# A change to a kernel

A Trainium2 kernel in raw Bass. Each change is traced through the code before it is run; then its result is given, and at the end why.

## The inputs

From the reference program:

~~~python
kernel_name = 'mk_seq_preln_d1_jaxref_r4_826e3a'
_drawn_inputs = setup_inputs
def setup_inputs(seed: int=0):
    np.random.seed(seed)
    _w = jnp.asarray
    def _L0_attn_setup():
        import jax, jax.numpy as jnp
        import numpy as np
        import math
        B, N, E, D = (4, 2048, 256, 64)
        key = jax.random.key(seed)
        kx, kq, kk, kv, ko = jax.random.split(key, 5)
        x = jax.random.normal(kx, (B, N, E), dtype=jnp.float32)
        wq = jnp.sign(jax.random.normal(kq, (D, E), dtype=jnp.float32)) / math.sqrt(E)
        wk = jnp.sign(jax.random.normal(kk, (D, E), dtype=jnp.float32)) / math.sqrt(E)
        wv = jnp.sign(jax.random.normal(kv, (D, E), dtype=jnp.float32)) / math.sqrt(E)
        wo = jnp.sign(jax.random.normal(ko, (E, D), dtype=jnp.float32)) / math.sqrt(D)
        return {'x': x, 'wq': wq, 'wk': wk, 'wv': wv, 'wo': wo}
    _L0_attn_in = _L0_attn_setup()
    def _L0_ffn_setup():
        import jax, jax.numpy as jnp
        import numpy as np
        import math
        BETA = 0.9
        THRESHOLD = 1.0
        NUM_STEPS = 5
        ALPHA = 2.0
        @jax.custom_vjp
        def spike_fn(u):
            return (u > 0).astype(u.dtype)
        def _spike_fwd(u):
            return (spike_fn(u), u)
        def _spike_bwd(u, g):
            s = jnp.pi / 2.0 * ALPHA * u
            return (g * (ALPHA / 2.0) / (1.0 + s * s),)
        spike_fn.defvjp(_spike_fwd, _spike_bwd)
        key = jax.random.key(seed)
        k1, k2, k3 = jax.random.split(key, 3)
        n_embd = 256
        x = jax.random.normal(k1, (4, 512, n_embd), dtype=jnp.float32)
        W_fc = jax.random.normal(k2, (4 * n_embd, n_embd), dtype=jnp.float32) / math.sqrt(n_embd)
        W_proj = jax.random.normal(k3, (n_embd, 4 * n_embd), dtype=jnp.float32) / math.sqrt(4 * n_embd)
        return {'x': x, 'W_fc': W_fc, 'W_proj': W_proj}
    _L0_ffn_in = _L0_ffn_setup()
    _d = {'L0_attn_x': _L0_attn_in['x'], 'L0_attn_wq': _L0_attn_in['wq'], 'L0_attn_wk': _L0_attn_in['wk'], 'L0_attn_wv': _L0_attn_in['wv'], 'L0_attn_wo': _L0_attn_in['wo'], 'L0_ffn_W_fc': _L0_ffn_in['W_fc'], 'L0_ffn_W_proj': _L0_ffn_in['W_proj']}
    _x0 = _d['L0_attn_x']
    _d['L0_attn_x'] = jax.random.normal(jax.random.fold_in(jax.random.key(seed), 1), (8, 1024, 256), dtype=_x0.dtype)
    del _x0
    return _d
def setup_inputs(seed=0):
    import zlib
    import numpy as np
    out = dict(_drawn_inputs(seed))
    spreads = {}
    factors = {}
    for name, (base, spread) in spreads.items():
        noise = np.random.default_rng([zlib.crc32(name.encode()), seed]).standard_normal(out[name].shape)
        drawn = base * np.exp(spread * noise) if base else spread * noise
        out[name] = jnp.asarray(drawn.astype(out[name].dtype))
    for name, factor in factors.items():
        out[name] = (out[name] * factor).astype(out[name].dtype)
    return out
~~~

## The kernel

This version passes the check below. Parts that the changes do not touch are left out, as marked.

~~~python
import concourse.bass as bass
from concourse import mybir
from contextlib import ExitStack
import math
import numpy as np
BATCHES, SEQ, EMB, HEAD, HID = 8, 1024, 256, 64, 1024
P = 128
GROUP = 512
TILES = GROUP // P
GROUPS = BATCHES * SEQ // GROUP
PER_BATCH = SEQ // GROUP
EC = EMB // P
FC = HID // P
GE = TILES * EMB
RING = 4
EPS = 1e-5
ATT_SCALE = math.sqrt(3.0 / HEAD)
BETA, THRESHOLD, NUM_STEPS = 0.9, 1.0, 5
# ... lines 19 to 39 left out
def build(nc, x, w_kv, w_qq, w_o, w_up, w_down, out):
# ... lines 41 to 46 left out
    with ExitStack() as ctx:
# ... lines 48 to 51 left out
        def sem(name):
            return ctx.enter_context(nc.semaphore(name))
# ... lines 54 to 56 left out
        wkv_h, wkv_l = (sb(f"wkv_{s}", [P, EC, 2 * HEAD], f32r) for s in "hl")
        wq_hl = sb("wq_hl", [P, EC, 2, HEAD], f32r)
        wup_h, wup_l = (sb(f"wup_{s}", [P, EC, HID], f32r) for s in "hl")
        wdn_h, wdn_l = (sb(f"wdn_{s}", [P, FC, EMB], f32r) for s in "hl")
        ident = sb("ident", [P, P])
        centre = sb("centre", [P, P])
        minus_mean = sb("minus_mean", [P, P])
        xs = sb("xs", [P, RING, GE])
        x1 = sb("x1", [P, RING, GE])
        turned = sb("turned", [P, GE])
        xT_h, xT_l = (sb(f"xT_{s}", [P, 2, EC, GROUP], f32r) for s in "hl")
        x2T_h, x2T_l = (sb(f"x2T_{s}", [P, 2, EC, GROUP], f32r) for s in "hl")
        qT = sb("qT", [P, 2, GROUP], f32r)
        kvT = sb("kvT", [P, GROUP])
        kv_scaled = sb("kv_scaled", [P, GROUP])
        x_block = sb("x_block", [P, EC * GROUP])
        kv = sb("kv", [P, TILES, 2, 2, HEAD], f32r)
# ... lines 74 to 78 left out
        hid_h, hid_l = (sb(f"hid_{s}", [P, 2, FC, GROUP], f32r) for s in "hl")
        wup_raw = hid[:, :, :].rearrange("p s n -> p (s n)")
# ... lines 81 to 87 left out
        rstd1 = sb("rstd1", [P, RING, TILES])
        theta = sb("theta", [P, NUM_STEPS])
        bound = sb("bound", [P, RING, TILES, NUM_STEPS])
        neg_half = sb("neg_half", [P, TILES])
        hid_ps = [bank(f"hid_ps{n}") for n in range(2)]
        y_ps = [bank(f"y_ps{n}") for n in range(2)]
        work_ps = [bank(f"work_ps{n}") for n in range(2)]
        kv_ps = bank("kv_ps")
# ... lines 96 to 103 stand in the diff
            return isinstance(r, int) and n < 3
        def turn_banks(n):
            return (work_ps, hid_ps, y_ps)[n]
        def x_turned(r, n, k):
            if by_matmul(r, n):
                return turn_banks(n)[k][:, :]
            return turned[:, k * GROUP:(k + 1) * GROUP]
        def x1_by_matmul(n):
            return n < 2
        def x1_turned(n, k):
            if x1_by_matmul(n):
                return (y_ps, work_ps)[n][k][:, :].rearrange("p (t n) -> p t n", t=TILES)
            return turned[:, :].rearrange("p (t k n) -> p k t n", t=TILES, k=EC)[:, k, :, :]
        def q_bank(r, n):
            return {0: work_ps[1], 2: y_ps[1]}.get(n, work_ps[0]) if isinstance(r, int) else work_ps[0]
        def kv_bank(r, n):
            return {1: y_ps[0]}.get(n, kv_ps) if isinstance(r, int) else kv_ps
        last_banks = work_ps + hid_ps
        LAST_ON_POOL, LAST_ON_DVE = 1, (0, 2, 3)
        last_cnt = relu[:, 0, 0:EMB]
        last_gt = hid[:, :, :].rearrange("p s n -> p (s n)")[:, 0:NUM_STEPS * EMB].rearrange("p (l n) -> p l n", l=NUM_STEPS)
        first_pair_loaded = sem("first_pair_loaded")
        x_block_loaded = sem("x_block_loaded")
        x_turn, first_x_turn = sem("x_turn"), sem("first_x_turn")
        x_loaded = [sem(f"x_loaded{n}") for n in range(RING)]
        x1_free = [sem(f"x1_free{n}") for n in range(RING)]
        w_loaded = {n: sem(f"w_loaded_{n}") for n in ("kv", "qq", "o", "up", "down")}
        ident_zero, ident_ready, half_ready = sem("ident_zero"), sem("ident_ready"), sem("half_ready")
        minus_mean_ready, centre_ready = sem("minus_mean_ready"), sem("centre_ready")
# ... lines 133 to 139 stand in the diff
        moments_ready = sem("moments_ready")
        aggregated = [sem(f"moments{n}_aggregated") for n in (1, 2)]
        rstd_ready = sem("rstd_ready")
        theta_ready, bound_ready = sem("theta_ready"), sem("bound_ready")
        x1_turn, first_x1_turn = sem("x1_turn"), sem("first_x1_turn")
        x1_blocks_written, x1_blocks_back = sem("x1_blocks_written"), sem("x1_blocks_back")
        xT_high, xT_ready = sem("xT_high"), sem("xT_ready")
# ... lines 147 to 152 stand in the diff
        att_done, x1_ready = sem("att_done"), sem("x1_ready")
        up_done, relu_done, hid_done = sem("up_done"), sem("relu_done"), sem("hid_done")
        hid_high, hid_ready = sem("hid_high"), sem("hid_ready")
        y_done, count_step, out_ready = sem("y_done"), sem("count_step"), sem("out_ready")
        last_y_done, last_step = sem("last_y_done"), sem("last_step")
        last_over, last_scaled, last_pool_step = sem("last_over"), sem("last_scaled"), sem("last_pool_step")
        y_free = sem("y_free")
# ... lines 160 to 162 left out
        def upto(r, n, per=1, plus=0):
            return counted(r, per * n + plus, per * UNROLL)
# ... lines 165 to 173 left out
        def there(r, n):
            return not isinstance(r, int) or 0 <= n < GROUPS
        def is_first(r, i):
            return isinstance(r, int) and i == 0
# ... lines 178 to 252 left out
        def _(pool):
# ... lines 254 to 263 left out
            nc.gpsimd.tensor_tensor(centre[:, :], ident[:, :], minus_mean[:, :], ALU.add).then_inc(centre_ready, 1)
            pool.wait_ge(half_ready, 1)
            def inverse_deviation(r, n):
                pool.wait_ge(moments_ready, upto(r, n + 1))
# ... lines 268 to 274 stand in the diff
                nc.gpsimd.tensor_tensor(low, src, high.bitcast(f32), ALU.subtract).then_inc(kv_ready, 1)
            def low_half_of_weights(out_high, raw, high, low, ready, h):
                pool.wait_ge(out_high, h + 1)
                chunks = slice(h * high.shape[1] // 2, (h + 1) * high.shape[1] // 2)
                nc.gpsimd.tensor_tensor(low[:, chunks, :], raw.rearrange("p (k n) -> p k n", k=low.shape[1])[:, chunks, :],
                                        high[:, chunks, :].bitcast(f32), ALU.subtract).then_inc(ready, 1)
            def x_low_half(r, n):
                for k in range(EC):
                    pool.wait_ge(xT_high, upto(r, n, EC, k + 1))
                    last = nc.gpsimd.tensor_tensor(xT_l[:, n % 2, k, :], x_turned(r, n, k),
                                                   xT_h[:, n % 2, k, :].bitcast(f32), ALU.subtract)
                last.then_inc(xT_ready, 1)
            def low_half(r, i, c):
                pool.wait_ge(hid_high, upto(r, i, FC, c + 1))
                nc.gpsimd.tensor_tensor(hid_l[:, i % 2, c, :], hid[:, c % 4, :], hid_h[:, i % 2, c, :].bitcast(f32),
                                        ALU.subtract).then_inc(hid_ready, 1)
            def step(r, i):
# ... lines 292 to 299 stand in the diff
                        x_low_half(r, i + 3)
                    if there(r, i):
                        low_half(r, i, c)
            def last_spikes_of_one_tile():
                t = LAST_ON_POOL
                mine = x1[:, (GROUPS - 1) % RING, t * EMB:(t + 1) * EMB]
# ... lines 306 to 310 left out
                nc.gpsimd.tensor_tensor(over[:, 0, :], over[:, 0, :], over[:, 1, :], ALU.add)\
                    .then_inc(last_pool_step, 1)
                pool.wait_ge(last_pool_step, 2)
                nc.gpsimd.tensor_tensor(over[:, 0, :], over[:, 0, :], over[:, 4, :], ALU.add)\
# ... lines 315 to 323 stand in the diff
        @block.scalar
        def _(act):
            def high_half_of_kv():
                act.wait_ge(wkv_centred, 1)
                nc.scalar.activation(wkv_h[:, :, :], small_centred(0), ACT.Copy).then_inc(wkv_high, 1)
# ... lines 329 to 331 left out
            def half_of_columns(loaded, raw, high, out_high, h):
                act.wait_ge(loaded, 16)
                chunks = slice(h * high.shape[1] // 2, (h + 1) * high.shape[1] // 2)
                nc.scalar.activation(high[:, chunks, :], raw.rearrange("p (k n) -> p k n", k=high.shape[1])[:, chunks, :],
                                     ACT.Copy).then_inc(out_high, 1)
            def rectify(r, i, c):
                act.wait_ge(up_done, upto(r, i, FC, c + 1))
                if there(r, i - 1) or c > 1:
                    act.wait_ge(hid_done, upto(r, i, FC, c - 1))
# ... lines 341 to 346 stand in the diff
            def high_half(r, i, c):
                act.wait_ge(hid_done, upto(r, i, FC, c + 1))
# ... lines 349 to 357 stand in the diff
                    act.wait_ge(energy_done, upto(r, n))
                src = kv_scaled[:, :].rearrange("p (a d) -> p a d", d=HEAD)
                dst = kv[:, :, :, 0, :].rearrange("p t s d -> p (t s) d")
                nc.scalar.activation(dst, src, ACT.Copy).then_inc(kv_high, 1)
            def q_high_half(r, n):
                act.wait_ge(q_done, upto(r, n + 1))
                if there(r, n - 2):
                    act.wait_ge(att_done, upto(r, n - 1))
                nc.scalar.activation(qT[0:HEAD, n % 2, :], q_bank(r, n)[0:HEAD, :], ACT.Copy).then_inc(q_high, 1)
            def energy_first_half(r, n):
                act.wait_ge(energy_done, upto(r, n + 1))
                if there(r, n - PER_BATCH):
                    act.wait_ge(energy_ready, upto_batches(r, n - 1))
                nc.scalar.activation(energy_half[:, :], e_ps[:, 0:HEAD], ACT.Copy, scale=ATT_SCALE)\
                    .then_inc(energy_out, 1)
            def eo_high_half(r, n):
                act.wait_ge(eo_done, upto_batches(r, n + 1))
                if there(r, n - 2):
                    act.wait_ge(att_done, upto(r, n - 1))
                nc.scalar.activation(eo_h[:, :], e_ps[:, 0:EMB], ACT.Copy).then_inc(eo_high, 1)
# ... lines 378 to 386 left out
            def x2T_high_half(r, n):
                if x1_by_matmul(n):
                    act.wait_ge(first_x1_turn, n + 1)
                else:
                    act.wait_ge(x1_turn, n - 1)
                if there(r, n - 2):
                    act.wait_ge(up_done, upto(r, n - 1, FC))
                for k in range(EC):
                    nc.scalar.activation(x2T_h[:, n % 2, k, :].rearrange("p (t n) -> p t n", t=TILES), x1_turned(n, k), ACT.Copy)\
                        .then_inc(x2T_high, 1)
# ... lines 397 to 403 stand in the diff
                    if c:
                        high_half(0, 0, c - 1)
# ... lines 406 to 422 left out
            def step(r, i):
# ... lines 424 to 426 left out
                for c in range(FC):
# ... lines 428 to 445 left out
                    if c == 6 and there(r, i + 1):
                        x2T_high_half(r, i + 1)
                if there(r, i):
                    high_half(r, i, FC - 1)
            high_half_of_kv()
            high_half_of_q()
# ... lines 452 to 470 stand in the diff
            act.wait_ge(hid_ready, GROUPS * FC)
            for level in range(NUM_STEPS):
                nc.scalar.activation(last_gt[:, level, :], last_banks[LAST_ON_POOL][:, 0:EMB], ACT.Sign, scale=-1.0,
                                     bias=bound[:, (GROUPS - 1) % RING, LAST_ON_POOL, level:level + 1]).then_inc(last_over, 1)
            act.wait_ge(last_over, NUM_STEPS)
            nc.scalar.activation(last_gt, last_gt, ACT.Relu, scale=-1.0).then_inc(last_over, 1)
# ... lines 477 to 479 left out
        def _(dve):
            def as_f32(half):
                return half.bitcast(f32)
# ... lines 483 to 485 left out
            def low_half_of_kv():
                dve.wait_ge(wkv_high, 1)
                nc.vector.tensor_tensor(wkv_l[:, :, :], small_centred(0), as_f32(wkv_h[:, :, :]), ALU.subtract).then_inc(wkv_ready, 1)
            def low_half_of_q():
# ... lines 490 to 512 stand in the diff
                nc.vector.tensor_tensor(low, src, as_f32(high), ALU.subtract).then_inc(kv_ready, 1)
            def moments(n, which):
                if which:
                    b = 2
                    if n:
                        dve.wait_ge(bound_ready, n)
                else:
                    b = n % 2
                    if n >= 2:
                        dve.wait_ge(rstd_ready, n - 1)
                for t in range(TILES):
                    if t == TILES // 2 and n == 0 and which == 0:
                        dve.wait_ge(x_loaded[0], 16)
                    last = nc.vector.bn_stats(stat[b][:, t, :], (xs, x1)[which][:, n % RING, t * EMB:(t + 1) * EMB])
                last.then_inc(stats_done[which], 1)
                dve.wait_ge(stats_done[which], n + 1)
                nc.vector.memset(credit[:, 1 + RING + which:2 + RING + which], 0.0)
                for t in range(TILES):
                    last = nc.vector.bn_aggr(mv[b][:, t, :], stat[b][:, t, :])
                last.then_inc(aggregated[which], 1)
                dve.wait_ge(aggregated[which], n + 1)
                if which:
                    if n == 0:
                        dve.wait_ge(theta_ready, NUM_STEPS)
                    nc.vector.scalar_tensor_tensor(
                        bound[:, n % RING, :, :], mv[b][:, :, 1:2].broadcast_to([P, TILES, NUM_STEPS]), EPS,
                        theta[:, :].unsqueeze(1).broadcast_to([P, TILES, NUM_STEPS]), ALU.add, ALU.mult).then_inc(bound_ready, 1)
                else:
                    nc.vector.tensor_scalar(ve[b][:, :], mv[b][:, :, 1], EPS, None, ALU.add).then_inc(moments_ready, 1)
            def turn_x1(n):
                dve.wait_ge(x1_blocks_back, 16 * (n - 1))
                dve.wait_ge(xT_ready, min(n + 3, GROUPS))
                if n >= GROUPS - 2:
                    dve.wait_ge(x2T_ready, n)
                nc.vector.transpose(turned[:, :], x_block[:, :]).then_inc(x1_turn, 1)
            def residual(r, n):
                dve.wait_ge(att_done, upto(r, n + 1))
                dve.wait_ge(x1_free[n % RING], upto_slot(r, n))
                for t in range(TILES):
                    cols = slice(t * EMB, (t + 1) * EMB)
# ... lines 553 to 558 stand in the diff
                for k in range(EC):
                    dve.wait_ge(xT_high, upto(r, n, EC, k + 1))
                    last = nc.vector.tensor_tensor(xT_l[:, n % 2, k, :], x_turned(r, n, k),
                                                   as_f32(xT_h[:, n % 2, k, :]), ALU.subtract)
                last.then_inc(xT_ready, 1)
            def x2T_low_half(r, n):
                for k in range(EC):
                    dve.wait_ge(x2T_high, upto(r, n, EC, k + 1))
                    low, high = (half[:, n % 2, k, :].rearrange("p (t n) -> p t n", t=TILES) for half in (x2T_l, x2T_h))
                    last = nc.vector.tensor_tensor(low, x1_turned(n, k), as_f32(high), ALU.subtract)
                last.then_inc(x2T_ready, 1)
            def turn_blocks(n):
# ... lines 571 to 586 stand in the diff
            def energy_sum(r, n):
                dve.wait_ge(energy_out, upto_batches(r, n + 1))
                if there(r, n - PER_BATCH):
                    dve.wait_ge(eo_done, upto_batches(r, n - 1))
                for twice in range(2):
                    last = nc.vector.scalar_tensor_tensor(energy[:, twice, :], e_ps[:, HEAD:P], ATT_SCALE,
                                                          energy_half[:, :], ALU.mult, ALU.add)
                last.then_inc(energy_ready, 1)
            def eo_low_half(r, n):
                dve.wait_ge(eo_high, upto_batches(r, n + 1))
                nc.vector.tensor_tensor(eo_l[:, :], e_ps[:, 0:EMB], as_f32(eo_h[:, :]), ALU.subtract)\
                    .then_inc(eo_ready, 1)
            PAIR_OPS = 2 * (NUM_STEPS + 1)
            COUNTED = PAIR_OPS - 2
            def spikes(r, n, pair, ops):
                def limit(level):
                    return bound[:, n % RING, 2 * pair + a, level:level + 1]
                for o in ops:
# ... lines 605 to 607 left out
                    cols = slice((2 * pair + a) * EMB, (2 * pair + a + 1) * EMB)
# ... lines 609 to 643 left out
            def first_moments(r, n):
                if isinstance(r, int) and n == 0:
                    dve.wait_ge(first_pair_loaded, 16)
                else:
                    dve.wait_ge(x_loaded[n % RING], upto_slot(r, n))
                moments(n, 0)
            def first_step():
                turn_blocks(3)
                xT_low_half(0, 2)
# ... lines 653 to 666 stand in the diff
                    return
                if there(r, i - 2):
                    spikes(r, i - 2, 1, range(0, PAIR_OPS // 2))
                if there(r, i + 2):
                    q_low_half(r, i + 2)
# ... lines 672 to 691 left out
                if there(r, i + 3):
                    kv_scale(r, i + 3)
                if there(r, i + 1) and not x1_by_matmul(i + 1):
                    turn_x1(i + 1)
                if there(r, i + 1):
                    x2T_low_half(r, i + 1)
                if there(r, i - 1):
# ... lines 699 to 722 stand in the diff
            mm = nc.tensor.matmul
            pe.wait_ge(ident_ready, 1)
            def three(dst, a, b, start, stop):
                mm(dst, a[0], b[0], start=start, stop=False)
                mm(dst, a[0], b[1], start=False, stop=False)
                return mm(dst, a[1], b[0], start=False, stop=stop)
            def keep_warm(rounds, idle=y_ps[1]):
                with pe.Fori(0, rounds) as _:
                    for _ in range(UNROLL):
                        nc.tensor.transpose(idle[:, 0:P], ident[:, :], ident[:, :])
            def turn_first(r, n):
                if n == 2:
                    pe.wait_ge(x2T_ready, 1)
                for t in range(TILES):
# ... lines 737 to 740 left out
                    for k in range(EC):
                        at = t * EMB + k * P
                        last = nc.tensor.transpose(turn_banks(n)[k][:, t * P:(t + 1) * P], xs[:, n, at:at + P], ident[:, :])
                last.then_inc(first_x_turn, 1)
            def centre_weights(loaded, raw, which, done):
                pe.wait_ge(loaded, 16)
                w = raw.rearrange("p (k n) -> p k n", k=EC)
                for k in range(EC):
                    for j in range(EC):
                        last = mm(small_centred(which)[:, k, :], (centre if j == k else minus_mean)[:, :], w[:, j, :],
# ... lines 751 to 786 stand in the diff
                last.then_inc(kvT_done, 1)
            def turn_kv(r, n):
# ... lines 789 to 795 stand in the diff
                    pe.wait_ge(xT_ready, n + 1)
                    pe.wait_ge(wq_ready, 1)
                else:
                    pe.wait_ge(x1_ready, n - 1)
                    if n == 3:
                        pe.wait_ge(x2T_ready, 2)
                both = [wq_hl[:, k, :, :].rearrange("p s d -> p (s d)") for k in range(EC)]
                mm(q_bank(r, n)[:, :], both[0], xT_h[:, n % 2, 0, :], start=True, stop=False)
                for k in range(EC):
                    mm(q_bank(r, n)[0:HEAD, :], wq_hl[:, k, 0, :], xT_l[:, n % 2, k, :], start=False, stop=False)
                last = mm(q_bank(r, n)[:, :], both[1], xT_h[:, n % 2, 1, :], start=False, stop=True)
                last.then_inc(q_done, 1)
            def energy_sum(r, n):
                pe.wait_ge(kv_ready, upto(r, n + 1))
                if not closes_batch(n):
# ... lines 811 to 817 stand in the diff
            def energy_times_wo(r, n):
                pe.wait_ge(energy_ready, upto_batches(r, n + 1))
                if isinstance(r, int) and n == PER_BATCH - 1:
                    pe.wait_ge(w_loaded["o"], 16)
                mm(e_ps[:, 0:EMB], energy[:, :, :].rearrange("p t d -> p (t d)"), wo2[:, :],
# ... lines 823 to 829 stand in the diff
                    mm(dst, q, eo_h[:, :], start=True, stop=False)
                    last = mm(dst, q, eo_l[:, :], start=False, stop=True)
                last.then_inc(att_done, 1)
            def project_up(r, i, c):
                if c == 0:
                    pe.wait_ge(x2T_ready, upto(r, i + 1))
                if c % (FC // 2) == 0 and i == 0:
                    pe.wait_ge(wup_ready, 2 + 4 * c // FC)
                if there(r, i - 1) or c > 1:
                    pe.wait_ge(relu_done, upto(r, i, FC, c - 1))
                for k in range(EC):
                    cols = slice(c * P, (c + 1) * P)
                    last = three(hid_ps[c % 2][:, :], (wup_h[:, k, cols], wup_l[:, k, cols]),
                                 (x2T_h[:, i % 2, k, :], x2T_l[:, i % 2, k, :]), k == 0, k == EC - 1)
                last.then_inc(up_done, 1)
            def project_down(r, n, c):
                t, half = c // 2, c % 2
# ... lines 847 to 852 left out
                dst = y_ps[t // 2][:, (t % 2) * EMB:(t % 2 + 1) * EMB]
                cols = slice(t * P, (t + 1) * P)
                for f in range(half * FC // 2, (half + 1) * FC // 2):
                    last = three(dst, (hid_h[:, n % 2, f, cols], hid_l[:, n % 2, f, cols]),
# ... lines 857 to 859 left out
            def last_project_down(t, halves):
                cols = slice(t * P, (t + 1) * P)
                for half in halves:
                    pe.wait_ge(hid_ready, (GROUPS - 1) * FC + (half + 1) * FC // 2)
                    for f in range(half * FC // 2, (half + 1) * FC // 2):
                        last = three(last_banks[t][:, 0:EMB], (hid_h[:, (GROUPS - 1) % 2, f, cols],
                                                               hid_l[:, (GROUPS - 1) % 2, f, cols]),
                                     (wdn_h[:, f, :], wdn_l[:, f, :]), f == 0, f == FC - 1)
# ... lines 868 to 875 stand in the diff
                        attend(0, 1)
                    if c == 2:
                        project_kv(0, 2)
                    if c == 3:
                        project_q(0, 2)
# ... lines 881 to 916 left out
            keep_warm(4)
            pe.wait_ge(centre_ready, 1)
            centre_weights(w_loaded["kv"], wkv_raw, 0, wkv_centred)
            centre_weights(w_loaded["qq"], wqq_raw, 1, wq_centred)
# ... lines 921 to 946 stand in the diff
    from concourse.bass_utils import run_bass_kernel_spmd
    def chunks(w):
        rows, n = w.shape
        return np.ascontiguousarray(w.reshape(rows // P, P, n).transpose(1, 0, 2).reshape(P, -1))
# ... lines 951 to 967 left out
~~~

## The check

Each version is built for the chip and then run in the instruction-level simulator with its race detector on. The run must end, and the outputs must be finite and agree with the reference within bounds. A version can fail by a data race, a semaphore race, a deadlock, NaN or inf, wrong values, a read of memory that it has not written, or a refusal by the build. The simulator fills memory that was never written with NaN and refuses most reads of bytes that still belong to an earlier tile.

## Change 1, to the kernel above

~~~diff
--- before.py
+++ after.py
@@ -96,8 +96,18 @@
         e_ps = bank("e_ps")
         def small_centred(which):
             return (y_ps[0], e_ps)[which][:, 0:2 * EC * HEAD].rearrange("p (k n) -> p k n", k=EC)
-        def up_block(b):
-            return (hid_ps[0], hid_ps[1], kv_ps, e_ps)[b][:, :]
+        def up_mean(h):
+            return (hid_ps[0], kv_ps)[h][:, :]
+        def up_sum(h):
+            return x1[:, 1, h * HID // 2:(h + 1) * HID // 2]
+        def kvT_of(n):
+            return turned[:, 0:GROUP] if n == 1 else kvT[:, :]
+        def kv_scaled_of(n):
+            return turned[:, GROUP:2 * GROUP] if n == 1 else kv_scaled[:, :]
+        def kv_of(n):
+            if n == 1:
+                return hid_h[:, 1, 0:2, :].rearrange("p c n -> p (c n)").rearrange("p (t s h d) -> p t s h d", t=TILES, s=2, h=2)
+            return kv[:, :, :, :, :]
         def up_columns(b):
             return b % EC, slice(b // EC * HID // 2, (b // EC + 1) * HID // 2)
         def by_matmul(r, n):
@@ -133,7 +143,8 @@
         wkv_centred, wq_centred = sem("wkv_centred"), sem("wq_centred")
         wkv_high, wkv_ready = sem("wkv_high"), sem("wkv_ready")
         wq_high, wq_ready = sem("wq_high"), sem("wq_ready")
-        wup_centred = sem("wup_centred")
+        wup_summed, wup_mean, wup_centred = sem("wup_summed"), sem("wup_mean"), sem("wup_centred")
+        first_x1_tile = sem("first_x1_tile")
         wup_high, wup_ready = sem("wup_high"), sem("wup_ready")
         wdn_high, wdn_ready = sem("wdn_high"), sem("wdn_ready")
         stats_done = [sem(f"stats{n}_done") for n in (1, 2)]
@@ -147,6 +158,7 @@
         x2T_high, x2T_ready = sem("x2T_high"), sem("x2T_ready")
         kvT_done, kvT_ready = sem("kvT_done"), sem("kvT_ready")
         kv_turned, kv_in_scale, kv_high, kv_ready = sem("kv_turned"), sem("kv_in_scale"), sem("kv_high"), sem("kv_ready")
+        first_kv_high_done = sem("first_kv_high_done")
         q_done, q_high, q_rest, q_ready = sem("q_done"), sem("q_high"), sem("q_rest"), sem("q_ready")
         energy_done, energy_out, energy_ready = sem("energy_done"), sem("energy_out"), sem("energy_ready")
         eo_done, eo_high, eo_ready = sem("eo_done"), sem("eo_high"), sem("eo_ready")
@@ -268,7 +280,7 @@
                 nc.gpsimd.tensor_tensor(rstd1[:, n % RING, :], ve[n % 2][:, :], neg_half[:, :], ALU.pow)\
                     .then_inc(rstd_ready, 1)
             def kv_low_half(r, n):
-                pool.wait_ge(kv_high, upto(r, n + 1))
+                pool.wait_ge(kv_high, n - 1)
                 src = kv_scaled[:, :].rearrange("p (a d) -> p a d", d=HEAD)
                 high = kv[:, :, :, 0, :].rearrange("p t s d -> p (t s) d")
                 low = kv[:, :, :, 1, :].rearrange("p t s d -> p (t s) d")
@@ -292,8 +304,8 @@
                 for c in range(FC):
                     if c == 4 and there(r, i + 3) and not is_first(r, i):
                         inverse_deviation(r, i + 3)
-                    if is_first(r, i) and c in (1, 6):
-                        inverse_deviation(r, 2 if c == 1 else 3)
+                    if is_first(r, i) and c == 4:
+                        inverse_deviation(r, 3)
                     if c == 7 and there(r, i + 3) and not is_first(r, i):
                         kv_low_half(r, i + 3)
                     if c == 2 and there(r, i + 3) and not is_first(r, i):
@@ -315,9 +327,25 @@
                     .then_inc(last_pool_step, 1)
                 pool.wait_ge(last_scaled, 1)
                 nc.gpsimd.tensor_tensor(mine, mine, last_cnt, ALU.add).then_inc(last_pool_step, 1)
+            def sum_of_up(h):
+                pool.wait_ge(w_loaded["up"], 16)
+                rows = wup_raw.rearrange("p (k n) -> p k n", k=EC)
+                cols = slice(h * HID // 2, (h + 1) * HID // 2)
+                nc.gpsimd.tensor_tensor(up_sum(h), rows[:, 0, cols], rows[:, 1, cols], ALU.add).then_inc(wup_summed, 1)
+            def low_half_of_up(b):
+                pool.wait_ge(wup_high, b + 1)
+                k, cols = up_columns(b)
+                rows = wup_raw.rearrange("p (k n) -> p k n", k=EC)
+                nc.gpsimd.tensor_tensor(wup_l[:, k, cols], rows[:, k, cols], wup_h[:, k, cols].bitcast(f32), ALU.subtract)\
+                    .then_inc(wup_ready, 1)
             inverse_deviation(0, 0)
+            sum_of_up(0)
             inverse_deviation(0, 1)
+            sum_of_up(1)
+            for b in range(4):
+                low_half_of_up(b)
             low_half_of_weights(wdn_high, wdn_raw, wdn_h, wdn_l, wdn_ready, 0)
+            inverse_deviation(0, 2)
             low_half_of_weights(wdn_high, wdn_raw, wdn_h, wdn_l, wdn_ready, 1)
             steps(pool, step)
             last_spikes_of_one_tile()
@@ -341,6 +369,8 @@
                 nc.scalar.activation(relu[:, c % 2, :], hid_ps[c % 2][:, :], ACT.Relu).then_inc(relu_done, 1)
             def square(r, i, c):
                 act.wait_ge(relu_done, upto(r, i, FC, c + 1))
+                if i == 0 and c < 4:
+                    act.wait_ge(wup_ready, (1, 3, 2, 4)[c])
                 if there(r, i - 1) or c > 3:
                     act.wait_ge(hid_ready, upto(r, i, FC, c - 3))
                 nc.scalar.activation(hid[:, c % 4, :], relu[:, c % 2, :], ACT.Square).then_inc(hid_done, 1)
@@ -349,9 +379,21 @@
                 nc.scalar.activation(hid_h[:, i % 2, c, :], hid[:, c % 4, :], ACT.Copy).then_inc(hid_high, 1)
             def kvT_out(r, n):
                 act.wait_ge(kvT_done, upto(r, n + 1))
-                if there(r, n - 1):
+                if n >= 2:
                     act.wait_ge(kv_turned, upto(r, n))
-                nc.scalar.activation(kvT[:, :], kv_bank(r, n)[:, :], ACT.Copy).then_inc(kvT_ready, 1)
+                nc.scalar.activation(kvT_of(n), kv_bank(r, n)[:, :], ACT.Copy).then_inc(kvT_ready, 1)
+            def kv_scale_by_tile(n):
+                act.wait_ge(kv_turned, n + 1)
+                act.wait_ge(rstd_ready, n + 1)
+                for t in range(TILES):
+                    cols = slice(t * P, (t + 1) * P)
+                    last = nc.scalar.activation(kv_scaled[:, cols], kv_bank(0, n)[:, cols], ACT.Copy, scale=rstd1[:, n, t:t + 1])
+                last.then_inc(kv_in_scale, 1)
+            def first_kv_high(n):
+                act.wait_ge(kv_in_scale, n + 1)
+                for pair in range(2):
+                    src = kv_scaled_of(n)[:, pair * 2 * P:(pair + 1) * 2 * P].rearrange("p (t s d) -> p t s d", t=2, s=2)
+                    nc.scalar.activation(kv_of(n)[:, 2 * pair:2 * pair + 2, :, 0, :], src, ACT.Copy).then_inc(first_kv_high_done, 1)
             def kv_high_half(r, n):
                 act.wait_ge(kv_in_scale, upto(r, n + 1))
                 if there(r, n - 1):
@@ -397,7 +439,8 @@
             def high_half_of_up(b):
                 act.wait_ge(wup_centred, b + 1)
                 k, cols = up_columns(b)
-                nc.scalar.activation(wup_h[:, k, cols], up_block(b), ACT.Copy).then_inc(wup_high, 1)
+                rows = wup_raw.rearrange("p (k n) -> p k n", k=EC)
+                nc.scalar.activation(wup_h[:, k, cols], rows[:, k, cols], ACT.Copy).then_inc(wup_high, 1)
             def first_step():
                 for c in range(FC):
                     rectify(0, 0, c)
@@ -452,19 +495,20 @@
             xT_high_half(0, 0)
             xT_high_half(0, 1)
             kvT_out(0, 0)
-            kv_high_half(0, 0)
+            q_high_half(0, 0)
+            kv_scale_by_tile(0)
+            first_kv_high(0)
             kvT_out(0, 1)
+            first_kv_high(1)
+            energy_first_half(0, PER_BATCH - 1)
+            eo_high_half(0, PER_BATCH - 1)
             high_half_of_up(0)
-            kv_high_half(0, 1)
-            q_high_half(0, 0)
-            energy_first_half(0, PER_BATCH - 1)
+            high_half_of_up(1)
             q_high_half(0, 1)
-            eo_high_half(0, PER_BATCH - 1)
-            high_half_of_up(1)
             half_of_columns(w_loaded["down"], wdn_raw, wdn_h, wdn_high, 0)
             high_half_of_up(2)
+            x2T_high_half(0, 0)
             high_half_of_up(3)
-            x2T_high_half(0, 0)
             steps(act, step)
             act.wait_ge(last_y_done, LAST_ON_POOL + 1)
             act.wait_ge(bound_ready, GROUPS)
@@ -490,23 +534,31 @@
                 dve.wait_ge(wq_high, 1)
                 nc.vector.tensor_tensor(wq_hl[:, :, 1, :], small_centred(1)[:, :, 0:HEAD], as_f32(wq_hl[:, :, 0, :]),
                                         ALU.subtract).then_inc(wq_ready, 1)
-            def low_half_of_up(b):
-                dve.wait_ge(wup_high, b + 1)
+            def centre_up(b):
+                dve.wait_ge(wup_mean, b // EC + 1)
                 k, cols = up_columns(b)
-                nc.vector.tensor_tensor(wup_l[:, k, cols], up_block(b), as_f32(wup_h[:, k, cols]), ALU.subtract).then_inc(wup_ready, 1)
+                rows = wup_raw.rearrange("p (k n) -> p k n", k=EC)
+                nc.vector.tensor_tensor(rows[:, k, cols], up_mean(b // EC), rows[:, k, cols], ALU.add).then_inc(wup_centred, 1)
+            def first_kv_low(n):
+                for pair in range(2):
+                    dve.wait_ge(first_kv_high_done, 2 * n + pair + 1)
+                    src = kv_scaled_of(n)[:, pair * 2 * P:(pair + 1) * 2 * P].rearrange("p (t s d) -> p t s d", t=2, s=2)
+                    last = nc.vector.tensor_tensor(kv_of(n)[:, 2 * pair:2 * pair + 2, :, 1, :], src,
+                                                   as_f32(kv_of(n)[:, 2 * pair:2 * pair + 2, :, 0, :]), ALU.subtract)
+                last.then_inc(kv_ready, 1)
             def kv_scale(r, n):
                 dve.wait_ge(kv_turned, upto(r, n + 1))
                 dve.wait_ge(rstd_ready, upto(r, n + 1))
-                if there(r, n - 1):
+                if n >= 2:
                     dve.wait_ge(kv_ready, upto(r, n))
                 if not isinstance(r, int) or n >= 2:
                     dve.wait_ge(q_ready, 3 if isinstance(r, int) and n == 2 else upto(r, n))
                 by_token = rstd1[:, n % RING, :].unsqueeze(2).broadcast_to([P, TILES, 2 * HEAD])
-                nc.vector.tensor_tensor(kv_scaled[:, :].rearrange("p (t d) -> p t d", t=TILES),
+                nc.vector.tensor_tensor(kv_scaled_of(n).rearrange("p (t d) -> p t d", t=TILES),
                                         kv_bank(r, n)[:, :].rearrange("p (t d) -> p t d", t=TILES),
                                         by_token, ALU.mult).then_inc(kv_in_scale, 1)
             def kv_low_half(r, n):
-                dve.wait_ge(kv_high, upto(r, n + 1))
+                dve.wait_ge(kv_high, n - 1)
                 src = kv_scaled[:, :].rearrange("p (a d) -> p a d", d=HEAD)
                 high = kv[:, :, :, 0, :].rearrange("p t s d -> p (t s) d")
                 low = kv[:, :, :, 1, :].rearrange("p t s d -> p (t s) d")
@@ -553,6 +605,8 @@
                     att = work_ps[t // 2][:, (t % 2) * EMB:(t % 2 + 1) * EMB]
                     last = nc.vector.scalar_tensor_tensor(x1[:, n % RING, cols], att, rstd1[:, n % RING, t:t + 1],
                                                           xs[:, n % RING, cols], ALU.mult, ALU.add)
+                    if n == 0 and t < TILES - 1:
+                        last.then_inc(first_x1_tile, 1)
                 last.then_inc(x1_ready, 1)
                 dve.wait_ge(x1_ready, upto(r, n + 1))
             def xT_low_half(r, n):
@@ -571,16 +625,25 @@
                 dve.wait_ge(x_block_loaded, BLOCK_LOADS * (n - BY_MATMUL + 1))
                 if n > BY_MATMUL:
                     dve.wait_ge(xT_ready, n)
+                else:
+                    dve.wait_ge(kv_ready, 2)
                 if n >= 5:
                     dve.wait_ge(x2T_ready, n - 2)
                 nc.vector.transpose(turned[:, :], x_block[:, :]).then_inc(x_turn, 1)
             def q_low_half(r, n):
+                q_rest_of(r, n)
+                q_sum(r, n)
+            def q_rest_of(r, n):
                 dve.wait_ge(q_high, upto(r, n + 1))
-                dve.wait_ge(kv_ready, 2 if isinstance(r, int) and n < 3 else upto(r, n + 1))
+                if n == 0:
+                    dve.wait_ge(kv_ready, 1)
+                if n >= 3:
+                    dve.wait_ge(kv_ready, n + 1)
                 if there(r, n - 1):
                     dve.wait_ge(q_ready, upto(r, n))
                 nc.vector.tensor_tensor(kv_scaled[HEAD:P, :], q_bank(r, n)[0:HEAD, :],
                                         as_f32(qT[0:HEAD, n % 2, :]), ALU.subtract).then_inc(q_rest, 1)
+            def q_sum(r, n):
                 dve.wait_ge(q_rest, upto(r, n + 1))
                 nc.vector.tensor_tensor(qT[HEAD:P, n % 2, :], q_bank(r, n)[HEAD:P, :], kv_scaled[HEAD:P, :], ALU.add)\
                     .then_inc(q_ready, 1)
@@ -653,14 +716,14 @@
                 first_moments(0, 2)
                 xT_low_half(0, 3)
                 residual(0, 1)
+                first_moments(0, 3)
                 q_low_half(0, 2)
                 kv_scale(0, 2)
                 kv_low_half(0, 2)
-                first_moments(0, 3)
                 x2T_low_half(0, 1)
+                moments(0, 1)
                 kv_scale(0, 3)
                 kv_low_half(0, 3)
-                moments(0, 1)
             def step(r, i):
                 if is_first(r, i):
                     first_step()
@@ -699,24 +762,24 @@
                     spikes(r, i - 1, 0, range(PAIR_OPS // 2, PAIR_OPS))
             first_moments(0, 0)
             low_half_of_kv()
+            low_half_of_q()
             xT_low_half(0, 0)
             xT_low_half(0, 1)
-            low_half_of_q()
             first_moments(0, 1)
-            kv_scale(0, 0)
-            kv_low_half(0, 0)
+            first_kv_low(0)
             kv_scale(0, 1)
-            low_half_of_up(0)
-            kv_low_half(0, 1)
-            q_low_half(0, 0)
+            first_kv_low(1)
+            q_rest_of(0, 0)
             energy_sum(0, PER_BATCH - 1)
+            q_sum(0, 0)
+            centre_up(0)
+            eo_low_half(0, PER_BATCH - 1)
+            centre_up(1)
+            residual(0, 0)
+            centre_up(2)
+            x2T_low_half(0, 0)
+            centre_up(3)
             q_low_half(0, 1)
-            eo_low_half(0, PER_BATCH - 1)
-            low_half_of_up(1)
-            residual(0, 0)
-            x2T_low_half(0, 0)
-            low_half_of_up(2)
-            low_half_of_up(3)
             steps(dve, step)
         @block.tensor
         def _(pe):
@@ -751,36 +814,57 @@
                                   start=(j == 0), stop=(j == EC - 1))
                 last.then_inc(done, 1)
             def turn_x1(n):
-                pe.wait_ge(x1_ready, n + 1)
+                if n:
+                    pe.wait_ge(x1_ready, n + 1)
                 for t in range(TILES):
+                    if n == 0 and t < TILES - 1:
+                        pe.wait_ge(first_x1_tile, t + 1)
+                    elif n == 0:
+                        pe.wait_ge(x1_ready, 1)
                     for k in range(EC):
                         at = t * EMB + k * P
                         last = nc.tensor.transpose((y_ps, work_ps)[n][k][:, t * P:(t + 1) * P], x1[:, n % RING, at:at + P],
                                                    ident[:, :])
                 last.then_inc(first_x1_turn, 1)
-            def centre_up(b, part):
-                k, cols = up_columns(b)
-                rows = wup_raw.rearrange("p (k n) -> p k n", k=EC)
-                if part == 0:
-                    pe.wait_ge(w_loaded["up"], 16)
-                    if b < 2:
-                        pe.wait_ge(xT_ready, 2)
-                    elif b == 2:
-                        pe.wait_ge(kv_in_scale, 1)
-                    else:
-                        pe.wait_ge(eo_ready, 1)
-                done = mm(up_block(b), (centre if part == k else minus_mean)[:, :], rows[:, part, cols],
-                          start=(part == 0), stop=(part == EC - 1))
-                if part == EC - 1:
-                    done.then_inc(wup_centred, 1)
+            def mean_of_up(h):
+                pe.wait_ge(wup_summed, h + 1)
+                pe.wait_ge(xT_ready, 2)
+                pe.wait_ge(kv_in_scale, 1)
+                mm(up_mean(h), minus_mean[:, :], up_sum(h), start=True, stop=True).then_inc(wup_mean, 1)
+            def first_project_kv(n):
+                if n == 0:
+                    pe.wait_ge(wkv_ready, 1)
+                dst = kv_bank(0, n)[:, :]
+                for k in range(EC):
+                    pe.wait_ge(xT_high, n * EC + k + 1)
+                    mm(dst, wkv_h[:, k, :], xT_h[:, n, k, :], start=(k == 0), stop=False)
+                    mm(dst, wkv_l[:, k, :], xT_h[:, n, k, :], start=False, stop=False)
+                pe.wait_ge(xT_ready, n + 1)
+                for k in range(EC):
+                    last = mm(dst, wkv_h[:, k, :], xT_l[:, n, k, :], start=False, stop=(k == EC - 1))
+                last.then_inc(kvT_done, 1)
+            def first_project_up():
+                for c in range(2):
+                    if c == 0:
+                        pe.wait_ge(wup_ready, 2)
+                    for k in range(EC):
+                        pe.wait_ge(x2T_high, k + 1)
+                        for half in (wup_h, wup_l):
+                            mm(hid_ps[c][:, :], half[:, k, c * P:(c + 1) * P], x2T_h[:, 0, k, :],
+                               start=(k == 0 and half is wup_h), stop=False)
+                pe.wait_ge(x2T_ready, 1)
+                for c in range(2):
+                    for k in range(EC):
+                        last = mm(hid_ps[c][:, :], wup_h[:, k, c * P:(c + 1) * P], x2T_l[:, 0, k, :],
+                                  start=False, stop=(k == EC - 1))
+                    last.then_inc(up_done, 1)
             def project_kv(r, n):
                 pe.wait_ge(xT_ready, upto(r, n + 1))
                 if there(r, n - 2):
-                    pe.wait_ge(kv_ready, upto(r, n))
-                if n == 0:
-                    pe.wait_ge(wkv_ready, 1)
-                if n == 2:
-                    pe.wait_ge(wup_ready, 3)
+                    if n == 2:
+                        pe.wait_ge(wup_centred, 4)
+                    else:
+                        pe.wait_ge(kv_in_scale, n)
                 for k in range(EC):
                     last = three(kv_bank(r, n)[:, :], (wkv_h[:, k, :], wkv_l[:, k, :]),
                                  (xT_h[:, n % 2, k, :], xT_l[:, n % 2, k, :]), k == 0, k == EC - 1)
@@ -789,7 +873,7 @@
                 pe.wait_ge(kvT_ready, upto(r, n + 1))
                 for t in range(TILES):
                     cols = slice(t * P, (t + 1) * P)
-                    last = nc.tensor.transpose(kv_bank(r, n)[:, cols], kvT[:, cols], ident[:, :])
+                    last = nc.tensor.transpose(kv_bank(r, n)[:, cols], kvT_of(n)[:, cols], ident[:, :])
                 last.then_inc(kv_turned, 1)
             def project_q(r, n):
                 if isinstance(r, int) and n < 3:
@@ -811,7 +895,7 @@
                     if there(r, n - PER_BATCH):
                         pe.wait_ge(eo_ready, upto_batches(r, n))
                 for t in range(TILES):
-                    flat = [kv[:, t, s, :, :].rearrange("p h d -> p (h d)") for s in range(2)]
+                    flat = [kv_of(n)[:, t, s, :, :].rearrange("p h d -> p (h d)") for s in range(2)]
                     last = mm(e_ps[:, 0:P], flat[1], flat[0], start=(t == 0 and not closes_batch(n)),
                               stop=(t == TILES - 1 and closes_batch(n)))
                 last.then_inc(energy_done, 1)
@@ -823,7 +907,7 @@
                    start=True, stop=True).then_inc(eo_done, 1)
             def attend(r, n):
                 pe.wait_ge(eo_ready, upto_batches(r, n + PER_BATCH))
-                pe.wait_ge(q_ready, upto(r, n + 2 if there(r, n + 1) and not (isinstance(r, int) and n == 1) else n + 1))
+                pe.wait_ge(q_ready, n + 2 if n >= 2 and there(r, n + 1) else n + 1)
                 for t in range(TILES):
                     dst = work_ps[t // 2][:, (t % 2) * EMB:(t % 2 + 1) * EMB]
                     q = qT[:, n % 2, t * P:(t + 1) * P]
@@ -868,8 +952,10 @@
                 if 1 in halves:
                     last.then_inc(last_y_done, 1)
             def first_step():
+                first_project_up()
                 for c in range(FC):
-                    project_up(0, 0, c)
+                    if c > 1:
+                        project_up(0, 0, c)
                     if c == 0:
                         turn_first(0, 2)
                     if c == 1:
@@ -921,26 +1007,22 @@
             turn_first(0, 0)
             turn_first(0, 1)
             keep_warm(2)
-            project_kv(0, 0)
-            centre_up(0, 0)
+            first_project_kv(0)
+            project_q(0, 0)
             turn_kv(0, 0)
-            project_kv(0, 1)
-            centre_up(0, 1)
+            first_project_kv(1)
             turn_kv(0, 1)
+            mean_of_up(0)
             energy_sum(0, 0)
-            project_q(0, 0)
-            centre_up(1, 0)
+            mean_of_up(1)
             energy_sum(0, 1)
+            energy_times_wo(0, PER_BATCH - 1)
+            keep_warm(3)
+            attend(0, 0)
+            keep_warm(4)
+            turn_x1(0)
             project_q(0, 1)
-            energy_times_wo(0, PER_BATCH - 1)
-            centre_up(1, 1)
-            centre_up(2, 0)
-            attend(0, 0)
-            centre_up(2, 1)
-            centre_up(3, 0)
-            centre_up(3, 1)
-            turn_x1(0)
-            keep_warm(3, work_ps[1])
+            keep_warm(1, work_ps[1])
             steps(pe, step)
 def kernel(L0_attn_x, L0_attn_wq, L0_attn_wk, L0_attn_wv, L0_attn_wo, L0_ffn_W_fc, L0_ffn_W_proj):
     import concourse.bacc as bacc
~~~

### Trace

1. Hunks in order.
 - Helpers: `up_mean` = `hid_ps[0]`, `kv_ps`; `up_sum` = halves of `x1[:, 1, :]`; for n=1, `kvT_of` and `kv_scaled_of` are the halves of `turned`, and `kv_of` is `hid_h[:, 1, 0:2, :]`.
 - New semaphores: `wup_summed`, `wup_mean`, `first_x1_tile`, `first_kv_high_done`.
 - Pool: `kv_high` wait becomes n-1; `inverse_deviation` 2 and 3 move; `sum_of_up` and `low_half_of_up` are added.
 - ACT: `square` waits on `wup_ready`; `kvT_out`, `kv_scale_by_tile`, `first_kv_high`; `high_half_of_up` reads SBUF; the preamble is reordered.
 - DVE: `centre_up`, `first_kv_low`, `kv_scale`, split `q_low_half`, per-tile increments in `residual`, an extra wait in `turn_blocks`, and reorders.
 - PE: `turn_x1` by tile, `mean_of_up`, `first_project_kv`, `first_project_up`, `project_kv` waits, `attend` count, reorders.

2. Is the new centring the same arithmetic? The old matmuls gave `centre` on chunk k plus `minus_mean` on the other. Now Pool adds the two chunks, `mm(up_mean(h), minus_mean[:, :], up_sum(h)...)` forms the negative mean, and `centre_up` adds it to the row. Since `centre` = `ident` + `minus_mean`, both agree. Shapes are [128,512] fp32, one bank. `centre_up` has one PSUM input; Pool touches SBUF only, as the Trainium skill's PSUM page requires.

3. Who owns the mean banks? `hid_ps` held turned x of group 1; `xT_ready, 2` covers its readers. `kv_ps` held turned kv of group 0; `kv_in_scale, 1` follows ACT's read. Afterwards, `first_project_up` takes `hid_ps[0]` after `wup_ready` 2, which implies `wup_high` 2 and so `wup_centred` 2, and both reads of that bank are over. `project_kv(0, 2)` takes `kv_ps` after `wup_centred` 4.

4. Can `kv_in_scale` be met by the wrong producer? ACT increments for n=0, DVE for n=1. DVE first runs `first_kv_low(0)`, which needs `first_kv_high_done` 1 and 2; ACT gives those only after its wait for `kv_in_scale` 1. The increments are therefore ordered.

5. `wup_raw` is `hid`. Is it overwritten early by `square`? Slot c covers elements 512c to 512c+511: c=0 is block 0, c=1 is chunk 0 second half, block 2; c=2 is block 1; c=3 is block 3. Required counts are b+1 = 1, 3, 2, 4, exactly the tuple. `wup_ready` comes from Pool alone in block order, and by then the sums, centring and ACT's high reads of that block are done. `centre_up(b)` writes only the half whose sum fed `wup_mean`, so Pool's other sum does not overlap.

6. `up_sum` lives in x1 slot 1. `residual(0, 1)` writes the slot; DVE has earlier waited `wup_mean` 2 in `centre_up(2)`, so PE has read both halves. Whether a raw weight shares the slot is in left-out lines, so nothing rests on that.

7. `turned` for n=1: ACT writes the first 512, PE transposes it, DVE writes the second 512 after `kv_turned` 2. `turn_blocks(3)` overwrites all 1024 after `kv_ready` 2, which follows PE's transpose, ACT's high copy and DVE's low. `kv_of(1)` is 2·512 = 1024 = 4·2·2·64. It is read by `energy_sum(0, 1)`; ACT rewrites `hid_h` slot 1 for group 1 only after later PE `up_done` counts, and PE matmuls complete in order.

8. The third axis of `kv` is k or v and the fourth is high or low. `first_kv_high` writes index 0 there from a source split (t s d), 256 columns per pair; `first_kv_low` writes index 1. `energy_sum` reads both through `kv_of`. Every byte has a writer before `kv_ready`.

9. `kv_high` now starts at n=2, so the nth increment is n-1: n=2 waits 1, n=3 waits 2, n=15 waits 14. `kv_high_half(2)` also waits `energy_done` 2, so `kv` of group 0 is free.

10. `kv_scaled` is shared with q. `q_rest_of(0, 0)` waits `kv_ready` 1, past all readers of group 0. `q_rest_of(0, 1)` waits `q_ready` 1; `q_rest_of(0, 2)` waits 2. `kv_scale(0, 2)` waits `q_ready` 3 and `kv_ready` 2. `q_sum(0, 0)` reads after `q_rest` 1, with only `energy_sum` between, which does not touch `kv_scaled`.

11. Work banks: q0 sits in `work_ps[1]`, and `attend(0, 0)` now needs just `q_ready` 1. Is q1 in `work_ps[0]` clobbered? `project_q(0, 1)` comes later on PE, after `turn_x1(0)` waited `x1_ready` 1, so `residual(0, 0)` has read both banks. `attend(0, 1)` waits `q_ready` 2. `keep_warm(1, work_ps[1])` hits a freed bank; the earlier warmers hit `y_ps[1]` before `turn_x1(0)` fills it.

12. `y_ps[0]`: kv weights are read before `wkv_ready`; kv1 is read before `kv_ready` 2; then x1 turned. `first_x1_tile` counts 1, 2, 3 and `x1_ready` covers tile 3. `e_ps` is free of the q weights through `wq_ready`.

13. Deadlock, preamble. PE reaches `mean_of_up(1)`, needing Pool's second sum, behind `inverse_deviation(0, 1)`, fed by DVE `first_moments(0, 1)`, earlier than any DVE wait on the mean. ACT's `q_high_half(0, 1)` waits on PE after `turn_x1(0)`, on `residual(0, 0)`, behind `centre_up(1)`, which needs only PE. ACT then gives up(2) after `centre_up(2)`, then x2T, then DVE `centre_up(3)`, then ACT up(3). No cycle.

14. Deadlock, first step. Pool waits `inverse_deviation(0, 2)` before `low_half(0, 0, 0)`, and `square` c=4 needs `hid_ready` 1. `first_moments(0, 2)` follows `xT_low_half(0, 2)`, which PE's `project_kv(0, 2)` at c=2 requires before chunk 3 anyway. ACT's left-out lines for that high half must precede chunk 3 in the passing code as well. `inverse_deviation(0, 3)` at c=4 needs `first_moments(0, 3)`, now earlier on DVE and waiting only `rstd_ready` 2. It closes.

15. `first_project_up` interleaves two accumulations in different banks, each with one start, so the `has_written` clearing, per bank and quadrant in the Trainium skill's PSUM page, does not mix them. `x2T_high` k+1 and `x2T_ready` 1 cover the operands; `up_done` rises twice, as `rectify` expects. `project_kv` for n≥3 waits `kv_in_scale` n, the last read of `kv_ps` by the previous group.

16. No fault survives. The riskiest new access is the reuse of `turned` and `hid_h` for kv of group 1, closed by `dve.wait_ge(kv_ready, 2)` and PE order. The raw weights' homes and DMA waits stay unseen. The forecast is a pass.

Verdict before the run: it passes the check (chance of passing: 80 in 100).

### Result

The version passed the check.

## Why change 1 passed

A near version failed with a data race:

~~~text
PsumBankConflict: PSUM bank conflict (core 0): DVE READ(kv_ps) and the earlier Activation READ(kv_ps) both use PSUM bank 6, partitions 0-31, and nothing orders them: the earlier instruction is Activation instruction #12 and engine DVE is only synchronized with Activation instructions through #9.
Prior Instruction I-802 : ACT Activation out=[dt.float32r@kv_set+768:[[1024, 128], [128, 2], [1, 64]]] in=[dt.float32@kv_ps_set+384:[[512, 128], [1, 128]], 0, dt.float32@rstd1_set+3:[[16, 128], [1, 1]], 0] func=ActivationFunctionType.Copy  update:S[kv_high_tile]++1
[cut]
~~~

From that version to this one (the hunks that bear on the fault; 9 others are left out):

~~~diff
--- before.py
+++ after.py
@@ -98,9 +98,11 @@
             return (y_ps[0], e_ps)[which][:, 0:2 * EC * HEAD].rearrange("p (k n) -> p k n", k=EC)
         def up_mean(h):
-            return hid_ps[h][:, :]
+            return (hid_ps[0], kv_ps)[h][:, :]
         def up_sum(h):
             return x1[:, 1, h * HID // 2:(h + 1) * HID // 2]
         def kvT_of(n):
             return turned[:, 0:GROUP] if n == 1 else kvT[:, :]
+        def kv_scaled_of(n):
+            return turned[:, GROUP:2 * GROUP] if n == 1 else kv_scaled[:, :]
         def kv_of(n):
             if n == 1:
@@ -381,13 +383,18 @@
                     act.wait_ge(kv_turned, upto(r, n))
                 nc.scalar.activation(kvT_of(n), kv_bank(r, n)[:, :], ACT.Copy).then_inc(kvT_ready, 1)
-            def kv_high_tiles(n):
+            def kv_scale_by_tile(n):
                 act.wait_ge(kv_turned, n + 1)
                 act.wait_ge(rstd_ready, n + 1)
                 for t in range(TILES):
-                    nc.scalar.activation(kv_of(n)[:, t, :, 0, :],
-                                         kv_bank(0, n)[:, t * P:(t + 1) * P].rearrange("p (s d) -> p s d", s=2),
-                                         ACT.Copy, scale=rstd1[:, n, t:t + 1]).then_inc(kv_high_tile, 1)
+                    cols = slice(t * P, (t + 1) * P)
+                    last = nc.scalar.activation(kv_scaled[:, cols], kv_bank(0, n)[:, cols], ACT.Copy, scale=rstd1[:, n, t:t + 1])
+                last.then_inc(kv_in_scale, 1)
+            def first_kv_high(n):
+                act.wait_ge(kv_in_scale, n + 1)
+                for pair in range(2):
+                    src = kv_scaled_of(n)[:, pair * 2 * P:(pair + 1) * 2 * P].rearrange("p (t s d) -> p t s d", t=2, s=2)
+                    nc.scalar.activation(kv_of(n)[:, 2 * pair:2 * pair + 2, :, 0, :], src, ACT.Copy).then_inc(first_kv_high_done, 1)
             def kv_high_half(r, n):
-                act.wait_ge(kv_in_scale, n - 1)
+                act.wait_ge(kv_in_scale, upto(r, n + 1))
                 if there(r, n - 1):
                     act.wait_ge(energy_done, upto(r, n))
@@ -490,7 +497,8 @@
             kvT_out(0, 0)
             q_high_half(0, 0)
-            kv_high_tiles(0)
+            kv_scale_by_tile(0)
+            first_kv_high(0)
             kvT_out(0, 1)
-            kv_high_tiles(1)
+            first_kv_high(1)
             energy_first_half(0, PER_BATCH - 1)
             eo_high_half(0, PER_BATCH - 1)
@@ -532,21 +540,20 @@
                 rows = wup_raw.rearrange("p (k n) -> p k n", k=EC)
                 nc.vector.tensor_tensor(rows[:, k, cols], up_mean(b // EC), rows[:, k, cols], ALU.add).then_inc(wup_centred, 1)
-            def kv_low_tiles(n):
-                dve.wait_ge(rstd_ready, n + 1)
-                for t in range(TILES):
-                    dve.wait_ge(kv_high_tile, n * TILES + t + 1)
-                    last = nc.vector.scalar_tensor_tensor(
-                        kv_of(n)[:, t, :, 1, :], kv_bank(0, n)[:, t * P:(t + 1) * P].rearrange("p (s d) -> p s d", s=2),
-                        rstd1[:, n, t:t + 1], as_f32(kv_of(n)[:, t, :, 0, :]), ALU.mult, ALU.subtract)
+            def first_kv_low(n):
+                for pair in range(2):
+                    dve.wait_ge(first_kv_high_done, 2 * n + pair + 1)
+                    src = kv_scaled_of(n)[:, pair * 2 * P:(pair + 1) * 2 * P].rearrange("p (t s d) -> p t s d", t=2, s=2)
+                    last = nc.vector.tensor_tensor(kv_of(n)[:, 2 * pair:2 * pair + 2, :, 1, :], src,
+                                                   as_f32(kv_of(n)[:, 2 * pair:2 * pair + 2, :, 0, :]), ALU.subtract)
                 last.then_inc(kv_ready, 1)
             def kv_scale(r, n):
                 dve.wait_ge(kv_turned, upto(r, n + 1))
                 dve.wait_ge(rstd_ready, upto(r, n + 1))
-                if there(r, n - 1):
+                if n >= 2:
                     dve.wait_ge(kv_ready, upto(r, n))
                 if not isinstance(r, int) or n >= 2:
                     dve.wait_ge(q_ready, 3 if isinstance(r, int) and n == 2 else upto(r, n))
                 by_token = rstd1[:, n % RING, :].unsqueeze(2).broadcast_to([P, TILES, 2 * HEAD])
-                nc.vector.tensor_tensor(kv_scaled[:, :].rearrange("p (t d) -> p t d", t=TILES),
+                nc.vector.tensor_tensor(kv_scaled_of(n).rearrange("p (t d) -> p t d", t=TILES),
                                         kv_bank(r, n)[:, :].rearrange("p (t d) -> p t d", t=TILES),
                                         by_token, ALU.mult).then_inc(kv_in_scale, 1)
@@ -756,6 +767,7 @@
             xT_low_half(0, 1)
             first_moments(0, 1)
-            kv_low_tiles(0)
-            kv_low_tiles(1)
+            first_kv_low(0)
+            kv_scale(0, 1)
+            first_kv_low(1)
             q_rest_of(0, 0)
             energy_sum(0, PER_BATCH - 1)
~~~

The deciding rule is from the Trainium skill's PSUM page: ScalarE and VectorE must not use one bank and 32-partition quadrant at once, reads against reads included. The message applies the same rule.

The easiest place to break was the first group's `kv_ps`. Here ACT does the scaled reads in `kv_scale_by_tile(0)`, from `kv_bank(0, n)[:, cols]` into SBUF `kv_scaled`. Only its last tile carries `last.then_inc(kv_in_scale, 1)`. `first_kv_high` waits for that, and `first_kv_low` waits for `first_kv_high_done`. DVE then subtracts from `kv_scaled_of(n)`, not from PSUM. For group 1 DVE alone does the scaling read of `y_ps[0]`, after `kv_turned` 2, which follows ACT's `kvT_out`.

The near version had both engines read the bank tile by tile. ACT incremented `kv_high_tile` after each tile, and DVE waited `n * TILES + t + 1` and then read `kv_bank(0, n)`. Disjoint columns do not help within one bank. The printed prior instruction reads `kv_ps_set+384`, so it is tile 3 of group 0, ACT #12. With the four tiles as #9 to #12, synchronization through #9 means one tile awaited, so DVE's instruction, which is not printed, is likely tile 0.

The trace in hindsight. Steps 3 and 4 come nearest: `kv_in_scale` 1 follows ACT's read, and DVE waits behind `first_kv_high_done`. Neither asks whether ACT and DVE read `kv_ps` together, the hazard of the near run; step 16 names `turned` and `hid_h` instead.

Step 14 is false in "waiting only `rstd_ready` 2": `first_moments(0, 3)` also waits on `x_loaded[n % RING]`, and `moments` on `stats_done` and `aggregated`. The conclusion stands.

Step 14 also guessed at left-out ACT lines. Steps 6 and 16 left the raw weights' homes unseen; the pass shows no clash there in the simulator. Steps 13 and 14 on deadlock are likewise settled for the simulator, while a chip run is not run.

To carry over. When two engines split a high and low half read from one PSUM bank, check that the second engine waits for the first engine's last read of that bank, or reads an SBUF copy. Per-tile semaphores over disjoint columns do not separate them.
